# Embedding lookups, pairwise dot-product interactions and a three-layer MLP for recommendation

A Trainium2 kernel in raw Bass, and a series of changes to it. Each change is traced through the code, then its result is given.

The batch is processed in tiles of 128 samples, two tiles to a pair. For each tile `gpsimd` gathers 16 large-table rows per sample into `vecs[j]`, while ten small tables are looked up by one-hot matmuls whose one-hot operands the vector engine makes. The tensor engine transposes the rows, the scalar engine copies them into `vecs_T[j]` and merges in the looked-up vectors, and `gram_part` forms each sample's 27 by 26 dot products in `gram`. The vector engine turns and folds `gram` into 351 pair products per sample, which are transposed again and fed with the dense vector through three layers. Five instruction streams run in a `Block`; `gpsimd` is fully unrolled and the other four have unrolled ends around a `Fori` loop, and hand-written semaphore counts such as `turned`, `copied`, `gram_ready` and `folded` order every buffer.

## The inputs

The reference program's inputs, by name, type and shape:

~~~text
r_dense_proj: float32 [2048, 128]
ids: int32 [2048, 26]
tbl_0: float32 [1000, 128]
tbl_1: float32 [1000, 128]
tbl_2: float32 [12500, 128]
tbl_3: float32 [1000, 128]
tbl_4: float32 [1250, 128]
tbl_5: float32 [125000, 128]
tbl_6: float32 [1250, 128]
tbl_7: float32 [12500, 128]
tbl_8: float32 [1000, 128]
tbl_9: float32 [1250, 128]
tbl_10: float32 [12500, 128]
tbl_11: float32 [1000, 128]
tbl_12: float32 [12500, 128]
tbl_13: float32 [1000, 128]
tbl_14: float32 [1250, 128]
tbl_15: float32 [1000, 128]
tbl_16: float32 [1250, 128]
tbl_17: float32 [12500, 128]
tbl_18: float32 [1000, 128]
tbl_19: float32 [12500, 128]
tbl_20: float32 [1000, 128]
tbl_21: float32 [1250, 128]
tbl_22: float32 [12500, 128]
tbl_23: float32 [1250, 128]
tbl_24: float32 [1000, 128]
tbl_25: float32 [1000, 128]
W_top1: float32 [607, 512]
b_top1: float32 [512]
W_top2: float32 [512, 256]
b_top2: float32 [256]
W_top3: float32 [256, 1]
~~~

## The kernel

This version passes the check below.

~~~python
from contextlib import ExitStack
import numpy as np
import concourse.bass as bass
from concourse import mybir
F32 = mybir.dt.float32
F32R = mybir.dt.float32r
I32 = mybir.dt.int32
ACT = mybir.ActivationFunctionType
ALU = mybir.AluOpType
P = 128
D = 128
TABLES = 26
VECS = TABLES + 1
LOOKUPS = 10
LOOK_ROWS = 1000
LOOK_K = 125
LOOK_CH = LOOK_ROWS // LOOK_K
UNIT_CH = LOOK_CH // 2
LOAD_K = LOOK_K // 16 * 16
RAWS = 4
SLOTS = 5
HALF_UNITS = LOOKUPS // 2
GATHERS = TABLES - LOOKUPS
ROWS = 1 + GATHERS
ROW = 28
HALF = ROW // 2
FOLD = HALF - 1
QUAD = 32
PAIRS = VECS * (VECS - 1) // 2
CHUNKS = 3
CHUNK = PAIRS // CHUNKS
GROUP = 4
GROUPS = -(-ROWS // GROUP)
HALF_GATHERS = GATHERS // 2
HALF_GROUPS = HALF_GATHERS // GROUP
PARTS = 4
GRAM_PARTS = tuple(QUAD * n // PARTS for n in range(PARTS + 1))
H1, H2 = 512, 256
def pair_rows(fields):
    vector = [0] + [1 + f for f in fields]
    rows = []
    for i in range(FOLD):
        for p in range(VECS):
            a, b = (p, i + HALF) if p < i + HALF else (i, p - FOLD)
            a, b = sorted((vector[a], vector[b]))
            rows.append(a * VECS - a * (a + 1) // 2 + b - a - 1)
    return np.array(rows)
def build(nc, dense, ids, look_ids, tables, look_tables, w1_dense, w1_pairs, b1, w2, b2, w3,
          fold_mask, identity, row_numbers, out):
    batch = dense.shape[0]
    tiles = batch // P
    pairs = tiles // 2
    assert tiles % 2 == 0 and pairs >= 3 and len(tables) == GATHERS and GROUPS == 5
    PAIR = 2 * P
    with ExitStack() as ctx:
        def sb(name, shape, dt=F32):
            return ctx.enter_context(nc.sbuf_tensor(name, shape, dt))
        def psum(name, shape):
            return ctx.enter_context(nc.psum_tensor(name, shape, F32))
        def sem(name):
            return ctx.enter_context(nc.semaphore(name))
        ids_sb = sb("ids_sb", [P, tiles, GATHERS], I32)
        vecs = [sb(f"vecs{j}", [P, ROWS, D]) for j in range(2)]
        vecs_T = [sb(f"vecs_T{j}", [D, P, ROW]) for j in range(2)]
        raw = [sb(f"raw{k}", [P, LOOK_CH * D]) for k in range(RAWS)]
        look_hi = sb("look_hi", [LOOK_K, LOOKUPS, LOOK_CH, D], F32R)
        look_lo = sb("look_lo", [LOOK_K, LOOKUPS, LOOK_CH, D], F32R)
        assert LOOKUPS % 2 == 0 and LOOKUPS % SLOTS == 0
        STEP_IDS = LOOKUPS // 2
        step_ids = [sb(f"step_ids{a}", [P, STEP_IDS, PAIR], I32) for a in range(2)]
        onehot = sb("onehot", [LOOK_K, SLOTS, UNIT_CH, PAIR], F32R)
        looked = sb("looked", [D, LOOKUPS, PAIR])
        row_no = sb("row_no", [P, LOOK_CH])
        gram_rows = sb("gram_rows", [P, 2, FOLD, QUAD])
        pair_rows_sb = sb("pair_rows_sb", [P, PAIRS])
        block_ip = pair_rows_sb[:, :].rearrange("p (i m) -> p i m", i=FOLD)
        dense_new = sb("dense_new", [D, PAIR])
        dense_T = sb("dense_T", [D, PAIR])
        pairs_T = sb("pairs_T", [P, CHUNKS, PAIR])
        h1_T = raw[3][:, 0:H1 // P * PAIR].rearrange("p (c b) -> p c b", c=H1 // P)
        h2_T = raw[0][:, 0:H2 // P * PAIR].rearrange("p (c b) -> p c b", c=H2 // P)
        y_col = raw[1][:, 0:2]
        w1_sb = sb("w1_sb", [P, 1 + CHUNKS, H1])
        w2_sb = sb("w2_sb", [P, H1 // P, H2])
        b2_sb = sb("b2_sb", [P, H2 // P])
        w3_sb = sb("w3_sb", [P, H2 // P])
        ident = sb("ident", [P, P])
        mask = sb("mask", [P, FOLD, FOLD], I32)
        look_odd = psum("look_odd", [D, 512])
        vec_act = [psum(f"vec_act{j}", [P, GROUP, P]) for j in range(2)]
        gram = psum("gram", [P, QUAD, QUAD])
        small = psum("small", [P, 512])
        hid1 = psum("hid1", [P, 2, PAIR])
        look_bank = psum("look_ps", [D, 512])
        look_ps = [look_bank[:, 0:PAIR], look_odd[:, 0:PAIR]]
        pairs_ps = small[:, 0:CHUNKS * P].rearrange("p (c b) -> p c b", c=CHUNKS)
        hid2 = small[:, :].rearrange("p (c b) -> p c b", c=H2 // P)
        y_ps = small[:, 0:2]
        hid1_bank = hid1[:, :, :].rearrange("p o b -> p (o b)")
        pairs_end = [bank[:, 0:CHUNKS * P].rearrange("p (c b) -> p c b", c=CHUNKS) for bank in (look_bank, hid1_bank)]
        gram_banks = gram[:, :, :].rearrange("p g n -> p (g n)")
        vec_banks = [bank[:, :, :].rearrange("p v b -> p (v b)") for bank in vec_act]
        hid1_end = [look_bank[:, 0:PAIR], gram_banks[:, 0:PAIR], gram_banks[:, 512:512 + PAIR], vec_banks[0][:, 0:PAIR]]
        hid2_end = [small[:, 0:PAIR], vec_banks[1][:, 0:PAIR]]
        y_end = look_odd[:, 0:2]
        def raw_table(f):
            return raw[f % RAWS][0:LOOK_K, :].rearrange("p (c d) -> p c d", c=LOOK_CH)
        w1_dense_raw = raw[LOOKUPS % RAWS][:, 0:2 * H1].rearrange("p (c n) -> p c n", c=2)
        ids_in = sem("ids_in")
        dense_in = [sem(f"dense_in{j}") for j in range(2)]
        gathered = [[sem(f"gathered{j}_{h}") for h in range(2)] for j in range(2)]
        step_ids_in = [sem(f"step_ids_in{a}") for a in range(2)]
        table_in = [sem(f"table_in{n}") for n in range(LOOKUPS)]
        table_high, table_split = sem("table_high"), sem("table_split")
        w1_dense_in = sem("w1_dense_in")
        onehot_made, onehot_used, looked_up, merged = sem("onehot_made"), sem("onehot_used"), sem("looked_up"), sem("merged")
        gather_begun, fold_begun = sem("gather_begun"), sem("fold_begun")
        gram_half0, gram_half1 = sem("gram_half0"), sem("gram_half1")
        ident_in, weights_in, mask_in, row_no_in = sem("ident_in"), sem("weights_in"), sem("mask_in"), sem("row_no_in")
        dve_set, w1d_summed = sem("dve_set"), sem("w1d_summed")
        turned, copied = sem("turned"), sem("copied")
        dense_copied, dense_moved = sem("dense_copied"), sem("dense_moved")
        gram_ready, gram_turned = sem("gram_ready"), sem("gram_turned")
        half_turned, half_copied, folded = sem("half_turned"), sem("half_copied"), sem("folded")
        pairs_ready, pairs_copied = sem("pairs_ready"), sem("pairs_copied")
        h1_ready, h1_copied = sem("h1_ready"), sem("h1_copied")
        h2_ready, h2_copied = sem("h2_ready"), sem("h2_copied")
        y_ready, y_copied, y_out = sem("y_ready"), sem("y_copied"), sem("y_out")
        def at(n):
            return bass.ds(n * P, P)
        def positive(n):
            return not isinstance(n, int) or n > 0
        FIRST_TURN, SECOND_TURN = 4, 8
        def q_bank(j, q):
            return (j * GROUPS + q) % 2
        def units(a):
            return [(i, (a * LOOKUPS + i) // 2, (a * LOOKUPS + i) % 2) for i in range(LOOKUPS)]
        with nc.Block() as block:
            @block.sync
            def _(sp):
                def load_dense(t, j):
                    if positive(t - 1):
                        sp.wait_ge(turned, GROUPS * (t - 1))
                    sp.dma_start(vecs[j][:, 0, :], dense[at(t), :]).then_inc(dense_in[j], 16)
                def load_step(s, a, pair):
                    if positive(s - 1):
                        sp.wait_ge(onehot_made, LOOKUPS * (s - 1))
                    first = a * LOOKUPS // 2
                    src = look_ids[first:first + STEP_IDS, bass.ds(pair * PAIR, PAIR)]
                    sp.dma_start(step_ids[a][:, :, :],
                                 src.unsqueeze(0).broadcast_to([P, STEP_IDS, PAIR])).then_inc(step_ids_in[a], 16)
                def load_table(f):
                    if f >= RAWS:
                        sp.wait_ge(table_split, f - RAWS + 1)
                    src = look_tables[f].rearrange("(p c) d -> p c d", c=LOOK_CH)
                    for rows in (slice(0, LOAD_K), slice(LOAD_K, LOOK_K)):
                        sp.dma_start(raw_table(f)[rows], src[rows]).then_inc(table_in[f], 16)
                def load_weight(dst, src):
                    sp.dma_start(dst, src).then_inc(weights_in, 16)
                sp.dma_start(ids_sb[:, :, :], ids).then_inc(ids_in, 16)
                sp.dma_start(row_no[:, :], row_numbers).then_inc(row_no_in, 16)
                load_step(0, 0, 0)
                load_table(0)
                sp.dma_start(ident[:, :], identity).then_inc(ident_in, 16)
                load_table(1)
                load_dense(0, 0)
                load_table(2)
                load_step(1, 1, 0)
                load_dense(1, 1)
                load_table(3)
                for f in range(4, LOOKUPS):
                    load_table(f)
                load_step(2, 0, 1)
                sp.dma_start(mask[:, :, :].rearrange("p i q -> p (i q)"), fold_mask).then_inc(mask_in, 16)
                load_weight(b2_sb[:, :], b2)
                load_weight(w3_sb[:, :], w3)
                load_weight(w1_sb[0:CHUNK, 1:3, :], w1_pairs[0:2 * CHUNK, :].rearrange("(c k) n -> k c n", k=CHUNK))
                load_weight(w1_sb[0:CHUNK, 3, :], w1_pairs[2 * CHUNK:3 * CHUNK, :])
                load_weight(w1_sb[CHUNK:CHUNK + 1, 3, :], b1)
                load_weight(w2_sb[:, :, :], w2.rearrange("(c k) n -> k c n", k=P))
                sp.wait_ge(table_split, LOOKUPS - RAWS + 1)
                sp.dma_start(w1_dense_raw, w1_dense.rearrange("(c k) n -> k c n", k=D)).then_inc(w1_dense_in, 16)
                load_step(3, 1, 1)
                load_dense(2, 0)
                load_dense(3, 1)
                with sp.Fori(2, pairs) as r:
                    load_step(2 * r, 0, r)
                    load_step(2 * r + 1, 1, r)
                    load_dense(2 * r, 0)
                    load_dense(2 * r + 1, 1)
                sp.wait_ge(y_out, 16 * (pairs + 1))
            @block.gpsimd
            def _(pool):
                def gather(t):
                    j = t % 2
                    if t >= 2:
                        pool.wait_ge(turned, GROUPS * (t - 1))
                        if t >= 3:
                            pool.wait_ge(gram_half1, t - 2)
                        pool.sem_inc(gather_begun, 1)
                    for k in range(GATHERS):
                        if k == HALF_GATHERS and t >= 2:
                            pool.wait_ge(gram_half0, t - 1)
                            pool.sem_inc(gather_begun, 1)
                        nc.gpsimd.indirect_dma_start(
                            out=vecs[j][:, 1 + k, :], out_offset=None, in_=tables[k],
                            in_offset=bass.IndirectOffsetOnAxis(ap=ids_sb[:, t, k:k + 1], axis=0),
                        ).then_inc(gathered[j][k // HALF_GATHERS], 16)
                pool.wait_ge(ids_in, 16)
                for t in range(tiles):
                    gather(t)
            @block.tensor
            def _(pe):
                def turn_group(t, j, q):
                    n = GROUPS * t + q
                    if positive(n - 1):
                        pe.wait_ge(copied, n - 1)
                    for v in range(q * GROUP, min(ROWS, (q + 1) * GROUP)):
                        last = nc.tensor.transpose(vec_act[q_bank(j, q)][:, v - q * GROUP, :], vecs[j][:, v, :],
                                                   ident[:, :])
                    last.then_inc(turned, 1)
                def rows_in(j, pair, half):
                    if half == 0:
                        pe.wait_ge(dense_in[j], 16 * (pair + 1))
                    pe.wait_ge(gathered[j][half], 16 * HALF_GATHERS * (pair + 1))
                def turn_half(t, j, pair, half):
                    rows_in(j, pair, half)
                    for q in range(HALF_GROUPS) if half == 0 else range(HALF_GROUPS, GROUPS):
                        turn_group(t, j, q)
                def look_up(s, a, pair, i):
                    _, f, half = units(a)[i]
                    bank = look_ps[i // 2 % 2]
                    if isinstance(pair, int) and pair == 0 and half == 0:
                        pe.wait_ge(table_split, f + 1)
                    pe.wait_ge(onehot_made, LOOKUPS * s + i + 1)
                    if half == 0 and i == 0 and positive(s):
                        pe.wait_ge(looked_up, LOOKUPS // 2 * s)
                    if half == 0 and i >= 4:
                        pe.wait_ge(looked_up, LOOKUPS // 2 * s + i // 2 - 1)
                    for c in range(UNIT_CH):
                        ch = half * UNIT_CH + c
                        nc.tensor.matmul(bank, look_hi[:, f, ch, :], onehot[:, i % SLOTS, c, :],
                                         start=ch == 0, stop=False)
                        last = nc.tensor.matmul(bank, look_lo[:, f, ch, :], onehot[:, i % SLOTS, c, :],
                                                start=False, stop=ch == LOOK_CH - 1)
                    last.then_inc(onehot_used, 1)
                def pairs_out(t, bank=pairs_ps):
                    pe.wait_ge(folded, t + 1)
                    if positive(t):
                        pe.wait_ge(pairs_copied, t)
                    for c in range(CHUNKS):
                        last = nc.tensor.transpose(
                            bank[0:CHUNK, c, :],
                            pair_rows_sb[:, c * CHUNK:(c + 1) * CHUNK], ident[:, :])
                    last.then_inc(pairs_ready, 1)
                def layer1_operands(o):
                    cols = slice(o * P, (o + 1) * P)
                    operands = [(w1_sb[:, 0, cols], dense_T[:, :])]
                    for c in range(CHUNKS):
                        k = CHUNK + (c == CHUNKS - 1)
                        operands.append((w1_sb[0:k, 1 + c, cols], pairs_T[0:k, c, :]))
                    return operands
                def layer2_operand(o, c):
                    return w2_sb[:, c, o * P:(o + 1) * P], h1_T[:, c, :]
                def layer1(m, half):
                    if half == 0:
                        pe.wait_ge(pairs_copied, 2 * m + 2)
                        pe.wait_ge(dense_moved, m + 1)
                    if half == 1:
                        pe.wait_ge(h1_copied, 2 * m + 1)
                    for o in range(2):
                        for c, operand in enumerate(layer1_operands(2 * half + o)):
                            last = nc.tensor.matmul(hid1[:, o, :], *operand, start=c == 0, stop=c == CHUNKS)
                    last.then_inc(h1_ready, 1)
                def layer2_begin(m, t):
                    pe.wait_ge(h1_copied, 2 * m + 1)
                    pe.wait_ge(pairs_copied, t)
                    for c in range(H1 // P // 2):
                        nc.tensor.matmul(hid2[:, 0, :], *layer2_operand(0, c), start=c == 0, stop=False)
                def layer2_end(m):
                    pe.wait_ge(h1_copied, 2 * m + 2)
                    for o in range(H2 // P):
                        for c in range(H1 // P // 2 if o == 0 else 0, H1 // P):
                            last = nc.tensor.matmul(hid2[:, o, :], *layer2_operand(o, c),
                                                 start=c == 0, stop=c == H1 // P - 1)
                    last.then_inc(h2_ready, 1)
                def layer2(m, t):
                    layer2_begin(m, t)
                    layer2_end(m)
                def layer3(m):
                    pe.wait_ge(h2_copied, m + 1)
                    for h in range(2):
                        for c in range(H2 // P):
                            last = nc.tensor.matmul(y_ps[:, h:h + 1], h2_T[:, c, h * P:(h + 1) * P], w3_sb[:, c:c + 1],
                                                    start=c == 0, stop=c == H2 // P - 1)
                    last.then_inc(y_ready, 1)
                def gram_part(j, part):
                    for g in range(GRAM_PARTS[part], GRAM_PARTS[part + 1]):
                        for s in range(P // QUAD):
                            v = vecs_T[j][:, s * QUAD + g, :]
                            last = nc.tensor.matmul(
                                gram[s * QUAD:s * QUAD + VECS, g, 0:2 * FOLD], v[:, 0:VECS],
                                v.rearrange("d (h n) -> d h n", h=2)[:, :, 0:FOLD], start=True, stop=True)
                    return last
                def wait_for_vecs(t):
                    pe.wait_ge(copied, GROUPS * (t + 1))
                    pe.wait_ge(merged, t + 1)
                    if positive(t):
                        pe.wait_ge(gram_turned, t)
                def gram_first(t, j):
                    wait_for_vecs(t)
                    pe.sem_inc(gram_half0, 1)
                    gram_part(j, 0)
                    gram_part(j, 1)
                def gram_second(j):
                    pe.sem_inc(gram_half1, 1)
                    gram_part(j, 2)
                    gram_part(j, 3).then_inc(gram_ready, 1)
                def tile(t, j, pair, first=False, mlp=True):
                    n, k, ahead = t + 1, 1 - j, pair + j
                    def unit(i):
                        look_up(t + 2, j, pair + 1, i)
                    rows_in(k, ahead, 0)
                    unit(0)
                    turn_group(n, k, 0)
                    unit(1)
                    turn_group(n, k, 1)
                    if not first:
                        pairs_out(t - 1)
                    unit(2)
                    unit(3)
                    if mlp and j == 0:
                        layer1(pair - 1, 0)
                    if mlp and j == 1:
                        layer2(pair - 1, t)
                    unit(4)
                    gram_first(t, j)
                    unit(5)
                    rows_in(k, ahead, 1)
                    turn_group(n, k, 2)
                    unit(6)
                    turn_group(n, k, 3)
                    if mlp and j == 0:
                        layer1(pair - 1, 1)
                    if mlp and j == 1:
                        layer3(pair - 1)
                    unit(7)
                    turn_group(n, k, 4)
                    unit(8)
                    unit(9)
                    gram_second(j)
                pe.wait_ge(ident_in, 16)
                pe.wait_ge(dve_set, 3)
                for i in range(LOOKUPS):
                    if i == FIRST_TURN:
                        turn_half(0, 0, 0, 0)
                    if i == SECOND_TURN:
                        turn_half(0, 0, 0, 1)
                    look_up(0, 0, 0, i)
                for i in range(LOOKUPS):
                    look_up(1, 1, 0, i)
                tile(0, 0, 0, first=True, mlp=False)
                tile(1, 1, 0, mlp=False)
                pe.wait_ge(w1d_summed, 1)
                pe.wait_ge(weights_in, 6 * 16)
                with pe.Fori(1, pairs - 1) as r:
                    tile(2 * r, 0, r)
                    tile(2 * r + 1, 1, r)
                last = tiles - 1
                turn_half(last, 1, pairs - 1, 0)
                pairs_out(last - 2)
                gram_first(last - 1, 0)
                layer1(pairs - 2, 0)
                turn_half(last, 1, pairs - 1, 1)
                gram_second(0)
                layer1(pairs - 2, 1)
                gram_first(last, 1)
                gram_second(1)
                pairs_out(last - 1, bank=pairs_end[0])
                layer2(pairs - 2, last - 1)
                pairs_out(last, bank=pairs_end[1])
                pe.wait_ge(dense_moved, pairs)
                pe.wait_ge(gram_turned, tiles)
                pe.wait_ge(pairs_copied, last)
                end_ops = [layer1_operands(o) for o in range(H1 // P)]
                for o in range(H1 // P):
                    nc.tensor.matmul(hid1_end[o], *end_ops[o][0], start=True, stop=False)
                layer3(pairs - 2)
                pe.wait_ge(pairs_copied, tiles)
                for o in range(H1 // P):
                    for c in range(1, 1 + CHUNKS):
                        end = nc.tensor.matmul(hid1_end[o], *end_ops[o][c], start=False, stop=c == CHUNKS)
                    end.then_inc(h1_ready, 1)
                pe.wait_ge(y_copied, pairs - 1)
                for c, o in ((0, 0), (0, 1), (1, 0), (1, 1), (2, 0), (3, 0), (2, 1), (3, 1)):
                    if o == 0:
                        pe.wait_ge(h1_copied, 2 * (pairs - 1) + c + 1)
                    end = nc.tensor.matmul(hid2_end[o], *layer2_operand(o, c), start=c == 0, stop=c == H1 // P - 1)
                    if c == H1 // P - 1:
                        end.then_inc(h2_ready, 1)
                pe.wait_ge(h2_copied, pairs + 1)
                for h in range(2):
                    for c in range(H2 // P):
                        end = nc.tensor.matmul(y_end[:, h:h + 1], h2_T[:, c, h * P:(h + 1) * P], w3_sb[:, c:c + 1],
                                               start=c == 0, stop=c == H2 // P - 1)
                end.then_inc(y_ready, 1)
            def copy_group(engine_copy, bank, j, q):
                lo, hi = q * GROUP, min(ROWS, (q + 1) * GROUP)
                return engine_copy(vecs_T[j][:, :, lo:hi], bank[:, 0:hi - lo, :].rearrange("d v b -> d b v"))
            @block.vector
            def _(dve):
                def turn(t):
                    dve.wait_ge(gram_ready, t + 1)
                    nc.vector.transpose(gram_rows[:, :, :, :].rearrange("p h n m -> p (h n m)"),
                                        gram[:, :, 0:2 * FOLD].rearrange("p g n -> p n g")).then_inc(gram_turned, 1)
                    dve.wait_ge(gram_turned, t + 1)
                    if positive(t):
                        dve.wait_ge(pairs_ready, t)
                    nc.vector.tensor_copy(block_ip, gram_rows[:, 1, :, 0:VECS]).then_inc(half_copied, 1)
                    dve.wait_ge(half_copied, t + 1)
                    dve.sem_inc(fold_begun, 1)
                    nc.vector.copy_predicated(block_ip[:, :, HALF:VECS], mask[:, :, :],
                                              gram_rows[:, 0, :, 1:HALF]).then_inc(folded, 1)
                def make_unit(s, a, i, f, half):
                    if positive(LOOKUPS * s + i + 1 - SLOTS):
                        dve.wait_ge(onehot_used, LOOKUPS * s + i + 1 - SLOTS)
                    for c in range(UNIT_CH):
                        ch = half * UNIT_CH + c
                        last = nc.vector.tensor_scalar(
                            onehot[:, i % SLOTS, c, :], step_ids[a][0:LOOK_K, f - a * LOOKUPS // 2, :],
                            row_no[0:LOOK_K, ch:ch + 1], None, ALU.is_equal)
                    last.then_inc(onehot_made, 1)
                def take_low(f):
                    dve.wait_ge(table_high, f + 1)
                    nc.vector.tensor_tensor(look_lo[:, f, :, :], raw_table(f), look_hi[:, f, :, :].bitcast(F32),
                                            ALU.subtract).then_inc(table_split, 1)
                def tile(t, j, pair, first=False, look=True):
                    made = units(j)
                    def unit(i):
                        if look:
                            make_unit(t + 2, j, *made[i])
                    if look:
                        dve.wait_ge(step_ids_in[j], 16 * (pair + 2))
                    for i in range(HALF_UNITS):
                        unit(i)
                    if not first:
                        turn(t - 1)
                    for i in range(HALF_UNITS, LOOKUPS):
                        unit(i)
                nc.vector.memset(gram[:, 0:16, :], 0.0).then_inc(dve_set, 1)
                nc.vector.memset(gram[:, 16:32, :], 0.0).then_inc(dve_set, 1)
                nc.vector.memset(pairs_T[96:P, CHUNKS - 1, :], 1.0).then_inc(dve_set, 1)
                dve.wait_ge(row_no_in, 16)
                for s in range(2):
                    dve.wait_ge(step_ids_in[s], 16)
                    for i, f, half in units(s):
                        make_unit(s, s, i, f, half)
                        if half == 1:
                            take_low(f)
                tile(0, 0, 0, first=True)
                dve.wait_ge(mask_in, 16)
                tile(1, 1, 0)
                dve.wait_ge(w1_dense_in, 16)
                nc.vector.tensor_tensor(w1_sb[:, 0, :], w1_dense_raw[:, 0, :], w1_dense_raw[:, 1, :],
                                        ALU.add).then_inc(w1d_summed, 1)
                with dve.Fori(1, pairs - 1) as r:
                    tile(2 * r, 0, r)
                    tile(2 * r + 1, 1, r)
                last = tiles - 1
                turn(last - 2)
                turn(last - 1)
                def turn_half(h):
                    return nc.vector.transpose(gram_rows[:, h, :, :].rearrange("p n m -> p (n m)"),
                                               gram[:, :, h * FOLD:(h + 1) * FOLD].rearrange("p g n -> p n g"))
                dve.wait_ge(gram_ready, tiles)
                dve.wait_ge(folded, last)
                turn_half(1).then_inc(half_turned, 1)
                turn_half(0).then_inc(gram_turned, 1)
                dve.wait_ge(gram_turned, tiles)
                dve.wait_ge(half_copied, tiles)
                dve.sem_inc(fold_begun, 1)
                nc.vector.copy_predicated(block_ip[:, :, HALF:VECS], mask[:, :, :],
                                          gram_rows[:, 0, :, 1:HALF]).then_inc(folded, 1)
            @block.scalar
            def _(act):
                def copy(t, j, pair, q):
                    bank = vec_act[q_bank(j, q)]
                    act.wait_ge(turned, GROUPS * t + q + 1)
                    if q == 0:
                        if j == 0 and positive(pair):
                            act.wait_ge(dense_moved, pair)
                        nc.scalar.copy(dense_new[:, j * P:(j + 1) * P], bank[:, 0, :]).then_inc(dense_copied, 1)
                    copy_group(nc.scalar.copy, bank, j, q).then_inc(copied, 1)
                def move_dense(pair):
                    act.wait_ge(dense_copied, 2 * pair + 2)
                    nc.scalar.copy(dense_T[:, :], dense_new[:, :]).then_inc(dense_moved, 1)
                def copy_pairs(t, j, bank=pairs_ps):
                    act.wait_ge(pairs_ready, t + 1)
                    nc.scalar.copy(pairs_T[0:CHUNK, :, j * P:(j + 1) * P], bank[0:CHUNK, :, :]).then_inc(pairs_copied, 1)
                def relu1(m, half):
                    act.wait_ge(h1_ready, 2 * m + half + 1)
                    nc.scalar.activation(h1_T[:, 2 * half:2 * half + 2, :], hid1[:, :, :], ACT.Relu).then_inc(h1_copied, 1)
                def relu2(m):
                    act.wait_ge(h2_ready, m + 1)
                    nc.scalar.activation(h2_T[:, 0, :], hid2[:, 0, :], ACT.Relu, bias=b2_sb[:, 0:1])
                    nc.scalar.activation(h2_T[:, 1, :], hid2[:, 1, :], ACT.Relu,
                                         bias=b2_sb[:, 1:2]).then_inc(h2_copied, 1)
                def result(m, bank=y_ps):
                    act.wait_ge(y_ready, m + 1)
                    act.wait_ge(y_out, 16 * (m + 1))
                    nc.scalar.copy(y_col, bank).then_inc(y_copied, 1)
                    act.wait_ge(y_copied, m + 1)
                    act.dma_start(out[:, bass.ds(2 * m, 2)], y_col).then_inc(y_out, 16)
                def take_looked(s, a, pair, i):
                    _, f, half = units(a)[i]
                    if half == 1:
                        if f == 0 and positive(pair):
                            act.wait_ge(merged, 2 * pair)
                        act.wait_ge(onehot_used, LOOKUPS * s + i + 1)
                        nc.scalar.copy(looked[:, f, :], look_ps[i // 2 % 2]).then_inc(looked_up, 1)
                def merge(t, j, pair):
                    act.wait_ge(looked_up, LOOKUPS * (pair + 1))
                    nc.scalar.copy(vecs_T[j][:, :, ROWS:VECS].rearrange("d b v -> d v b"),
                                   looked[:, :, j * P:(j + 1) * P]).then_inc(merged, 1)
                def tile(t, j, pair, first=False, mlp=True):
                    n, k = t + 1, 1 - j
                    def unit(i):
                        take_looked(t + 2, j, pair + 1, i)
                    if j == 1:
                        move_dense(pair)
                    copy(n, k, pair + j, 0)
                    copy(n, k, pair + j, 1)
                    if not first:
                        copy_pairs(t - 1, 1 - j)
                    if j == 0:
                        merge(t, 0, pair)
                        merge(t + 1, 1, pair)
                    unit(1)
                    unit(3)
                    if mlp and j == 0:
                        relu1(pair - 1, 0)
                    if mlp and j == 1:
                        relu2(pair - 1)
                    copy(n, k, pair + j, 2)
                    unit(5)
                    copy(n, k, pair + j, 3)
                    if mlp and j == 0:
                        relu1(pair - 1, 1)
                    if mlp and j == 1:
                        result(pair - 1)
                    unit(7)
                    copy(n, k, pair + j, 4)
                    unit(9)
                def take_high(f):
                    act.wait_ge(table_in[f], 2 * 16)
                    nc.scalar.copy(look_hi[:, f, :, :], raw_table(f)).then_inc(table_high, 1)
                act.sem_inc(y_out, 16)
                ahead = LOOKUPS // 2
                for k in range(ahead):
                    take_high(k)
                for s in range(2):
                    for i, f, half in units(s):
                        if s == 0 and i == FIRST_TURN:
                            for q in range(HALF_GROUPS):
                                copy(0, 0, 0, q)
                        if s == 0 and i == SECOND_TURN:
                            for q in range(HALF_GROUPS, GROUPS):
                                copy(0, 0, 0, q)
                        take_looked(s, s, 0, i)
                        if half == 1 and f + ahead < LOOKUPS:
                            take_high(f + ahead)
                tile(0, 0, 0, first=True, mlp=False)
                act.wait_ge(dve_set, 3)
                act.wait_ge(weights_in, 6 * 16)
                tile(1, 1, 0, mlp=False)
                with act.Fori(1, pairs - 1) as r:
                    tile(2 * r, 0, r)
                    tile(2 * r + 1, 1, r)
                last = tiles - 1
                for q in range(HALF_GROUPS):
                    copy(last, 1, pairs - 1, q)
                copy_pairs(last - 2, 1)
                merge(last - 1, 0, pairs - 1)
                merge(last, 1, pairs - 1)
                relu1(pairs - 2, 0)
                for q in range(HALF_GROUPS, GROUPS):
                    copy(last, 1, pairs - 1, q)
                relu1(pairs - 2, 1)
                move_dense(pairs - 1)
                copy_pairs(last - 1, 0, pairs_end[0])
                act.wait_ge(half_turned, 1)
                act.wait_ge(pairs_ready, last)
                nc.scalar.copy(block_ip, gram_rows[:, 1, :, 0:VECS]).then_inc(half_copied, 1)
                relu2(pairs - 2)
                copy_pairs(last, 1, pairs_end[1])
                result(pairs - 2)
                for o in range(H1 // P):
                    act.wait_ge(h1_ready, 2 * (pairs - 1) + o + 1)
                    nc.scalar.activation(h1_T[:, o, :], hid1_end[o], ACT.Relu).then_inc(h1_copied, 1)
                for o in range(H2 // P):
                    act.wait_ge(h2_ready, pairs - 1 + o + 1)
                    nc.scalar.activation(h2_T[:, o, :], hid2_end[o], ACT.Relu, bias=b2_sb[:, o:o + 1]).then_inc(h2_copied, 1)
                result(pairs - 1, y_end)
def kernel(**inputs):
    import concourse.bacc as bacc
    from concourse.bass_utils import run_bass_kernel_spmd
    nc = bacc.Bacc("TRN2", target_bir_lowering=False, num_devices=1)
    w1 = np.asarray(inputs["W_top1"])
    dense = np.ascontiguousarray(inputs["r_dense_proj"])
    ids = np.asarray(inputs["ids"])
    small = [f for f in range(TABLES) if inputs[f"tbl_{f}"].shape[0] == LOOK_ROWS][:LOOKUPS]
    large = [f for f in range(TABLES) if f not in small]
    arrays = {
        "dense": dense,
        "ids": np.ascontiguousarray(ids[:, large].reshape(-1, P, GATHERS).transpose(1, 0, 2)),
        "look_ids": np.ascontiguousarray(ids[:, small].T),
        "w1_dense": np.ascontiguousarray(np.concatenate([w1[0:D], w1[D + PAIRS:]], axis=0)),
        "w1_pairs": np.ascontiguousarray(w1[D:D + PAIRS][pair_rows(large + small)]),
        "b1": np.ascontiguousarray(np.asarray(inputs["b_top1"]).reshape(1, H1)),
        "w2": np.ascontiguousarray(inputs["W_top2"]),
        "b2": np.ascontiguousarray(np.asarray(inputs["b_top2"]).reshape(H2 // P, P).T),
        "w3": np.ascontiguousarray(np.asarray(inputs["W_top3"]).reshape(H2 // P, P).T),
        "fold_mask": np.ascontiguousarray(np.broadcast_to(
            np.triu(np.ones((FOLD, FOLD), np.int32)).reshape(1, -1), (P, FOLD * FOLD))),
        "identity": np.eye(P, dtype=np.float32),
        "row_numbers": np.arange(P * LOOK_CH, dtype=np.float32).reshape(P, LOOK_CH),
    }
    for f in range(TABLES):
        arrays[f"tbl_{f}"] = np.ascontiguousarray(inputs[f"tbl_{f}"])
    ap = {name: nc.dram_tensor(name, a.shape, mybir.dt.from_np(a.dtype), kind="ExternalInput").ap()
          for name, a in arrays.items()}
    out = nc.dram_tensor("y", (P, dense.shape[0] // P), F32, kind="ExternalOutput").ap()
    build(nc, ap["dense"], ap["ids"], ap["look_ids"], [ap[f"tbl_{f}"] for f in large],
          [ap[f"tbl_{f}"] for f in small], ap["w1_dense"], ap["w1_pairs"], ap["b1"], ap["w2"], ap["b2"],
          ap["w3"], ap["fold_mask"], ap["identity"], ap["row_numbers"], out)
    r = run_bass_kernel_spmd(nc, [arrays], core_ids=[0])
    return np.ascontiguousarray(r.results[0]["y"].T).reshape(dense.shape[0], 1)
~~~

## The check

Each version is built for the chip and then run in the instruction-level simulator with its race detector on. The run must end, and the outputs must be finite and agree with the reference within bounds. A version can fail by a data race (a PSUM bank conflict among them), a semaphore race, a deadlock, NaN or inf, wrong values, a read of memory that it has not written, or a refusal by the build. The simulator fills memory that was never written with NaN and refuses most reads of bytes that still belong to an earlier tile.

## Change 1, to the kernel above

~~~diff
--- before.py
+++ after.py
@@ -195,13 +195,8 @@
                     j = t % 2
                     if t >= 2:
                         pool.wait_ge(turned, GROUPS * (t - 1))
-                        if t >= 3:
-                            pool.wait_ge(gram_half1, t - 2)
                         pool.sem_inc(gather_begun, 1)
                     for k in range(GATHERS):
-                        if k == HALF_GATHERS and t >= 2:
-                            pool.wait_ge(gram_half0, t - 1)
-                            pool.sem_inc(gather_begun, 1)
                         nc.gpsimd.indirect_dma_start(
                             out=vecs[j][:, 1 + k, :], out_offset=None, in_=tables[k],
                             in_offset=bass.IndirectOffsetOnAxis(ap=ids_sb[:, t, k:k + 1], axis=0),
@@ -309,12 +304,10 @@
                         pe.wait_ge(gram_turned, t)
                 def gram_first(t, j):
                     wait_for_vecs(t)
-                    pe.sem_inc(gram_half0, 1)
-                    gram_part(j, 0)
+                    gram_part(j, 0).then_inc(gram_half0, 1)
                     gram_part(j, 1)
                 def gram_second(j):
-                    pe.sem_inc(gram_half1, 1)
-                    gram_part(j, 2)
+                    gram_part(j, 2).then_inc(gram_half1, 1)
                     gram_part(j, 3).then_inc(gram_ready, 1)
                 def tile(t, j, pair, first=False, mlp=True):
                     n, k, ahead = t + 1, 1 - j, pair + j
~~~

The change removes the `gpsimd` waits on `gram_half0` and `gram_half1` and the second `gather_begun` increment, and attaches the two `gram_half` increments to matmuls of `gram_part`. Two things are to be checked: whether the `turned` wait alone keeps a gather from overwriting `vecs[j]` rows before their transposes have read them, and whether each `gathered[j][h]` count that `rows_in` awaits comes only from the gathers it names.

`gather(t)` writes `vecs[j][:, 1 + k, :]` with `j = t % 2`, so it replaces rows of tile t-2. The only readers of those rows are the transposes in `turn_group`; `gram_part` reads `vecs_T[j]`. Each tile has `GROUPS` = 5 groups covering all 17 rows, each ending in `last.then_inc(turned, 1)`. The wait `pool.wait_ge(turned, GROUPS * (t - 1))` therefore needs every group of tiles 0 to t-2. The Trainium skill's page "TensorE: Matmul & The Clock Gate" makes a transpose a matmul and has matmuls end in program order, so the count means all those reads are done.

`gathered[j][h]` receives 8 gathers times 16, or 128 per tile, and `rows_in` asks for 128 times `pair + 1`. The next gathers on that semaphore belong to tile t+2 and stand behind `turned` at 5(t+1). That count includes group 4 of tile t, which the tensor engine issues after both `rows_in` halves of tile t. No later gather can fill the count early, and no engine now waits on `gram_half0`, `gram_half1` or `gather_begun`.

Verdict: it passes the check.

Result: the version passed the check.

## Change 2, on top of change 1

This one passes the check and is taken as given; a later change starts from it.

~~~diff
--- before.py
+++ after.py
@@ -115,7 +115,6 @@
         w1_dense_in = sem("w1_dense_in")
         onehot_made, onehot_used, looked_up, merged = sem("onehot_made"), sem("onehot_used"), sem("looked_up"), sem("merged")
         gather_begun, fold_begun = sem("gather_begun"), sem("fold_begun")
-        gram_half0, gram_half1 = sem("gram_half0"), sem("gram_half1")
         ident_in, weights_in, mask_in, row_no_in = sem("ident_in"), sem("weights_in"), sem("mask_in"), sem("row_no_in")
         dve_set, w1d_summed = sem("dve_set"), sem("w1d_summed")
         turned, copied = sem("turned"), sem("copied")
@@ -304,10 +303,10 @@
                         pe.wait_ge(gram_turned, t)
                 def gram_first(t, j):
                     wait_for_vecs(t)
-                    gram_part(j, 0).then_inc(gram_half0, 1)
+                    gram_part(j, 0)
                     gram_part(j, 1)
                 def gram_second(j):
-                    gram_part(j, 2).then_inc(gram_half1, 1)
+                    gram_part(j, 2)
                     gram_part(j, 3).then_inc(gram_ready, 1)
                 def tile(t, j, pair, first=False, mlp=True):
                     n, k, ahead = t + 1, 1 - j, pair + j
~~~

## Change 3, on top of change 2

~~~diff
--- before.py
+++ after.py
@@ -33,7 +33,7 @@
 GROUPS = -(-ROWS // GROUP)
 HALF_GATHERS = GATHERS // 2
 HALF_GROUPS = HALF_GATHERS // GROUP
-PARTS = 4
+PARTS = LOOKUPS // 2
 GRAM_PARTS = tuple(QUAD * n // PARTS for n in range(PARTS + 1))
 H1, H2 = 512, 256
 def pair_rows(fields):
~~~

The change sets `PARTS` to `LOOKUPS // 2` instead of 4, which recomputes the boundaries in `GRAM_PARTS`. Two things are to be checked: whether the `gram_part` calls in `gram_first` and `gram_second` together cover every `g` from 0 to `QUAD - 1`, and whether the matmul that raises `gram_ready` comes after every write to `gram` that `turn` reads for that tile.

`LOOKUPS // 2` is 5, so `GRAM_PARTS` becomes (0, 6, 12, 19, 25, 32). `gram_first` calls parts 0 and 1, and `gram_second` calls parts 2 and 3. These run `g` from 0 to 24. Part 4, with `g` = 25 to 31, is called nowhere, so seven of the 32 blocks get no matmul in any tile.

`gram_ready` is raised by the matmul for `g` = 24 in the last quadrant. It is the last one issued for the tile, and matmuls complete in order, so `turn` races with nothing. But `turn` reads all 32 values of `g`. Blocks 25 to 31 still hold what `nc.vector.memset(gram[:, 16:32, :], 0.0)` put there, so the read is finite.

The 32 by 32 transpose turns block `g` of quadrant s into partition 32s + g of `gram_rows`. Partitions 25 to 31 of each quadrant, 28 samples in every tile, therefore carry zero for all 351 products into `block_ip`, `pairs_T` and `layer1`. Their outputs lose the whole interaction term and come out wrong.

Verdict: it gives wrong values.

Result: the version gave wrong values.

~~~text
output 0 (2048, 1): relative error 1.253e-01 (under 2e-2 is asked for); farthest at (441, 0): -0.1359754353761673 for 0.07497822493314743
~~~

## Change 4, on top of change 1

~~~diff
--- before.py
+++ after.py
@@ -195,8 +195,13 @@
                     j = t % 2
                     if t >= 2:
                         pool.wait_ge(turned, GROUPS * (t - 1))
+                        if t >= 3:
+                            pool.wait_ge(gram_half1, t - 2)
                         pool.sem_inc(gather_begun, 1)
                     for k in range(GATHERS):
+                        if k == HALF_GATHERS and t >= 2:
+                            pool.wait_ge(gram_half0, t - 1)
+                            pool.sem_inc(gather_begun, 1)
                         nc.gpsimd.indirect_dma_start(
                             out=vecs[j][:, 1 + k, :], out_offset=None, in_=tables[k],
                             in_offset=bass.IndirectOffsetOnAxis(ap=ids_sb[:, t, k:k + 1], axis=0),
@@ -466,7 +471,6 @@
                     return nc.vector.transpose(gram_rows[:, h, :, :].rearrange("p n m -> p (n m)"),
                                                gram[:, :, h * FOLD:(h + 1) * FOLD].rearrange("p g n -> p n g"))
                 dve.wait_ge(gram_ready, tiles)
-                dve.wait_ge(folded, last)
                 turn_half(1).then_inc(half_turned, 1)
                 turn_half(0).then_inc(gram_turned, 1)
                 dve.wait_ge(gram_turned, tiles)
~~~

The change puts back the `gpsimd` waits on `gram_half0` and `gram_half1` and the second `gather_begun` increment, and removes the vector engine's wait on `folded` before the final `turn_half(1)`. Two things are to be checked: whether the last `turn_half` writes to `gram_rows` are ordered after the preceding fold's reads, and whether every restored wait is met by an increment that does not depend on the gathers it holds.

`turn(last - 1)` ends in a `copy_predicated` that reads `gram_rows[:, 0, :, 1:HALF]` and raises `folded` to `last`. Next come `dve.wait_ge(gram_ready, tiles)`, `turn_half(1)` and `turn_half(0)`. The first writes half 1, whose earlier reader was already awaited through `half_copied`. The second writes half 0, which the fold reads.

Inside the loop `gram_ready` carries this order, because `pairs_out(t - 1)` waits on `folded` before `gram_first(t, j)`. In the tail `gram_first(last, 1)` and `gram_second(1)` stand before `pairs_out(last - 1, bank=pairs_end[0])`. So `gram_ready` reaches `tiles` having required `folded` only up to `last - 1`. The Trainium skill's page "VectorE: DVE Perf Modes" calls the drain a start-to-start gap and no data-visibility fence, so adjacency on the queue supplies no semaphore order either.

The restored waits are met: `gram_half1` at t-2 comes from tile t-3 and `gram_half0` at t-1 from tile t-2, both ahead of the `rows_in` for tile t. The write of `gram_rows` half 0 by `turn_half(0)` is a data race with the fold's read.

Verdict: it fails with a data race.

Result: the version failed with a data race.

~~~text
RaceCondition: Single-core race (core 0)
WRITE(gram_rows) without proper synchronization with prior op READ(gram_rows) which is DVE instruction #699, but this WRITE is only synchronized with DVE instructions through #698.
Prior Instruction I-3179 : DVE CopyPredicated out=[dt.float32@pair_rows_sb_set+14:[[351, 128], [27, 13], [1, 13]]] in=[dt.int32@mask_set:[[169, 128], [1, 169]], dt.float32@gram_rows_set+1:[[832, 128], [32, 13], [1, 13]]]  update:S[folded]++1
Current Instruction I-3182 : DVE StreamTranspose out=[dt.float32@gram_rows_set:[[832, 128], [1, 416]]] in=[dt.float32@gram_set:[[1024, 128], [1, 13], [32, 32]]]  update:S[gram_turned]++1
~~~

## Change 5, on top of change 1

~~~diff
--- before.py
+++ after.py
@@ -195,8 +195,13 @@
                     j = t % 2
                     if t >= 2:
                         pool.wait_ge(turned, GROUPS * (t - 1))
+                        if t >= 3:
+                            pool.wait_ge(gram_half1, t - 2)
                         pool.sem_inc(gather_begun, 1)
                     for k in range(GATHERS):
+                        if k == HALF_GATHERS and t >= 2:
+                            pool.wait_ge(gram_half0, t - 1)
+                            pool.sem_inc(gather_begun, 1)
                         nc.gpsimd.indirect_dma_start(
                             out=vecs[j][:, 1 + k, :], out_offset=None, in_=tables[k],
                             in_offset=bass.IndirectOffsetOnAxis(ap=ids_sb[:, t, k:k + 1], axis=0),
~~~

The change puts back the `gpsimd` waits on `gram_half0` and `gram_half1` and the second `gather_begun` increment, with the `gram_half` increments attached to matmuls of `gram_part`. Two things are to be checked: whether each wait's count is reached before the tensor engine blocks in `rows_in` on the gathers behind it, and whether every gather into `vecs[j]` follows the transposes that read its earlier rows.

`gram_first` and `gram_second` each run once per tile, so `gram_half0` and `gram_half1` rise by one per tile when the last matmul of part 0 or part 2 completes. For tile t, `gpsimd` waits for `gram_half1` at t-2, raised in tile t-3, and before gather 8 for `gram_half0` at t-1, raised in tile t-2. The tensor engine first asks for tile t's gathers at the `rows_in(k, ahead, 0)` that opens `tile` t-1, or for the last tile in the `turn_half` after the loop. Both increments lie earlier in its program. `gram_first` of tile t-2 itself needs `copied` at 5(t-1), which rests on gathers of tiles up to t-2, and the `rows_in` ahead of it in `tile` t-2 asks for the first half of tile t-1's gathers, which `gpsimd` issues before any of tile t's. The loop ends with tile `last - 2`, whose `gram_first` supplies the count `last - 1` that the last gather needs.

Gathers for tile t replace tile t-2's rows in `vecs[j]`. Both halves still stand behind `pool.wait_ge(turned, GROUPS * (t - 1))`, and 5(t-1) counts all five transpose groups of tiles 0 to t-2. Each increment is attached to the group's last transpose, and transposes complete in program order.

Verdict: it passes the check.

Result: the version passed the check.
